# A change to a kernel

A Trainium2 kernel in raw Bass. Each change is traced through the code before it is run; then its result is given, and at the end why.

## The inputs

From the reference program:

~~~python
kernel_name = 'mk_macaron_d2_jaxref_r8_c251b0'
~~~

The reference program's inputs, by name, type and shape:

~~~text
L0_attn_hidden_states: float32 [4, 512, 128]
L0_attn_wq: float32 [128, 1024]
L0_attn_wk: float32 [128, 1024]
L0_attn_wv: float32 [128, 1024]
L0_attn_wo: float32 [1024, 128]
L0_attn_rel_emb: float32 [32, 16]
L0_ffn_W_r: float32 [128, 128]
L0_ffn_W_k: float32 [128, 128]
L0_ffn_W_v: float32 [128, 128]
L0_ffn_mu_r: float32 [128]
L0_ffn_mu_k: float32 [128]
L1_attn_Wz: float32 [128, 128]
L1_attn_bz: float32 [128]
L1_attn_Wh: float32 [128, 128]
L1_attn_bh: float32 [128]
L1_attn_gamma: float32 [128]
L1_attn_beta: float32 [128]
L1_ffn_wqkv: float32 [2, 128, 1536]
L1_ffn_q_scale: float32 [2, 64]
L1_ffn_k_scale: float32 [2, 64]
L1_ffn_wo: float32 [2, 512, 128]
L1_ffn_ln_g: float32 [2, 128]
L1_ffn_ln_b: float32 [2, 128]
L1_ffn_w1: float32 [2, 128, 682]
L1_ffn_b1: float32 [2, 682]
L1_ffn_w2: float32 [2, 341, 128]
L1_ffn_b2: float32 [2, 128]
~~~

## The kernel

This version passes the check below. Parts that the changes do not touch are left out, as marked.

~~~python
from contextlib import ExitStack
import concourse.bass as bass
from concourse import mybir
from concourse.alu_op_type import AluOpType as ALU
F32 = mybir.dt.float32
ACT = mybir.ActivationFunctionType
AX_X = mybir.AxisListType.X
P = 128
D = 128
B, T = 4, 512
NT = T // P
PADT = T + 1
LN_EPS = 1e-5
H5, DK = 16, 64
PAIRS = H5 // 2
BUCKETS = 32
BW = T + (NT - 1) * P
DELTAS = 2 * T
DEPTH, H8, INNER, WIN = 2, 8, 512, 64
KEYS = WIN + P
HID = 341
HIDP = 384
HB = HIDP // P
MASKED = -1.0e30
# ... lines 25 to 29 left out
C_B1 = C_B2 + DEPTH
# ... lines 31 to 33 left out
LA_QK, LA_V, LA_S, LA_PT, LA_O = 0, 2, 3, 5, 7
class Kernel:
    def __init__(self, nc, ctx, dram):
        self.nc, self.ctx, self.dram = nc, ctx, dram
        self.ps = ctx.enter_context(nc.psum_tensor("ps", [P, 8, 512], F32))
# ... lines 39 to 42 left out
        self.centre = self.consts[:, P:2 * P]
        self.average = self.consts[:, 2 * P:3 * P]
        self.mask = self.consts[:, 3 * P:3 * P + KEYS]
        self.rope = self.sb("rope", [P, 4, NT, DK])
        self.vec = self.sb("vec", [P, NVEC + 4])
        self.small_w = self.sb("small_w", [P, 5, P])
        self.arena = self.sb("arena", [P, 44000])
# ... lines 50 to 55 left out
    def sem(self, name):
        return self.ctx.enter_context(self.nc.semaphore(name))
    def shared(self, name):
        if name not in self.shared_sems:
            self.shared_sems[name] = self.sem(name)
        return self.shared_sems[name]
    def carve(self, *shape):
        n = 1
        for s in shape:
            n *= s
        flat = self.arena[:, self.top:self.top + n]
        self.top += n
        assert self.top <= 44000, self.top
        if len(shape) == 1:
            return flat
        names = "abcd"[:len(shape)]
        return flat.rearrange(f"p ({' '.join(names)}) -> p {' '.join(names)}",
                              **{k: v for k, v in zip(names[1:], shape[1:])})
    def vcol(self, c):
        return self.vec[:, c:c + 1]
def wait_apart(k, eng, name, sem, value):
    eng.wait_ge(sem, value)
    eng.sem_inc(k.held[name], 1)
class LayerNorm:
    def __init__(self, k, src, dst, gate, eps=LN_EPS):
        self.k, self.src, self.dst, self.gate, self.eps = k, src, dst, gate, eps
        self.n0 = B * len(k.norms)
        k.norms.append(self)
        self.centred, self.squared, self.variance, self.logged, self.rstd_ready, self.ready = (
            k.shared(f"norm_{n}") for n in ("centred", "squared", "variance", "logged", "rstd", "ready"))
# ... lines 86 to 113 left out
class ChannelMix:
# ... lines 115 to 117 left out
        self.scaled = k.shared("mix_scaled")
        self.mixed = k.shared("mix_mixed")
        self.projected = k.shared("mix_projected")
        self.gated = k.shared("mix_gated")
        self.relued = k.shared("mix_relued")
        self.squared = k.shared("mix_squared")
# ... lines 124 to 134 left out
    def act(self, act):
        k, nc = self.k, self.k.nc
        for b in range(B):
            act.wait_ge(*self.ready(b))
            for j, c in enumerate((C_MUR, C_MUK)):
                nc.scalar.activation(self.mu_h[:, j, b, :], k.y[:, b, 1:PADT], ACT.Copy,
                                     scale=k.vcol(c)).then_inc(self.scaled, 1)
# ... lines 142 to 187 left out
class MinGru:
# ... lines 189 to 191 left out
        self.gated = k.sem(f"{name}_gated")
# ... lines 193 to 212 left out
    def act(self, act):
        k, nc = self.k, self.k.nc
        for b in range(B):
            act.wait_ge(self.projected, 2 * b + 2)
            nc.scalar.activation(self.pos[:, b, :], k.ps[:, 2 * b + 1, :], ACT.Relu, bias=k.vcol(C_BH)).then_inc(self.relued, 1)
            nc.scalar.activation(self.low[:, b, :], k.ps[:, 2 * b + 1, :], ACT.Relu, bias=k.vcol(C_NBH),
                                 scale=-1.0).then_inc(self.relued, 1)
            nc.scalar.activation(self.decay[:, b, :], k.ps[:, 2 * b, :], ACT.Sigmoid, bias=k.vcol(C_NBZ),
                                 scale=-1.0).then_inc(self.gated, 1)
# ... lines 222 to 249 left out
def tiles(a):
    return a.rearrange("p (t c) -> p t c", c=P)
def reversed_tiles(a):
    return tiles(a)[:, :, ::-1]
class T5Attention:
    TILES = 2 * NT
# ... lines 256 to 258 left out
        sem = lambda n: k.sem(f"{name}_{n}")
        self.wq, self.wk, self.wv = k.carve(H5 * DK), k.carve(H5 * DK), k.carve(H5 * DK)
        self.wo = k.carve(PAIRS, P)
# ... lines 262 to 265 left out
        self.bias = k.carve(2, 2, BW)
# ... lines 267 to 286 left out
        self.scored, self.biased, self.exped = sem("scored"), sem("biased"), sem("exped")
# ... lines 288 to 290 left out
        self.done, self.last = self.added, B * PAIRS + 1
    def sp(self, sp):
# ... lines 293 to 303 left out
        rows = d["rel_rows"]
        for h in range(H5):
            shifted = bass.AP(tensor=rows.tensor, offset=h * DELTAS, ap=[[1, P], [1, BW]])
            sp.dma_start(self.bias_all[:, h, :], shifted).then_inc(self.bias_loaded, 16)
    def stage_proj(self, pool, s, pair):
# ... lines 309 to 311 left out
        for n, w in enumerate((self.wq, self.wk, self.wv)):
            last = nc.gpsimd.tensor_copy(self.wp[:, s, n, :], w[:, bass.ds(j * P, P)])
        last.then_inc(self.proj_staged, 1)
    def stage_out(self, pool, s, pair):
# ... lines 316 to 318 left out
        last = nc.gpsimd.tensor_copy(self.bias[:, s, :, :], self.bias_all[:, bass.ds(2 * j, 2), :])
# ... lines 320 to 340 left out
    def pe(self, pe):
        k, nc, ps = self.k, self.k.nc, self.k.ps
# ... lines 343 to 345 left out
        for j in range(2):
            last = nc.tensor.matmul(ps[0:H5, j, :], self.rel, self.onehot[0:BUCKETS, j * 512:(j + 1) * 512], start=True, stop=True)
# ... lines 348 to 355 left out
        def v_proj(s, n, x0):
            pe.wait_ge(self.x0_read, x0)
            for t in range(NT):
                last = nc.tensor.matmul(X0[:, t * P:(t + 1) * P], self.hid[:, s, t * P:(t + 1) * P], self.wp[:, s, 2, :],
                                        start=True, stop=True)
            last.then_inc(self.v_made, 1)
        def score(t, it):
            s, h, qt = t // 8, t % 8 // NT, t % NT
            if t % 8 == 0:
                pe.wait_ge(self.k_read, 2 * it + s + 1)
            pe.wait_ge(self.biased, 16 * it + (1 if t < 3 else t - 1))
            nc.tensor.matmul(ps[:, T5_S + t % 3, :], self.q[h * DK:(h + 1) * DK, s, qt * P:(qt + 1) * P],
                             self.kk[h * DK:(h + 1) * DK, s, :], start=True, stop=True).then_inc(self.scored, 1)
        def turn(t, it):
            pe.wait_ge(self.exped, 16 * it + t + 1)
            pe.wait_ge(self.turn_odd if t % 2 else self.turn_even, 8 * it + t // 2 + 1)
            for c in range(NT):
                last = nc.tensor.transpose(ps[:, T5_PT + t % 2, c * P:(c + 1) * P], self.e[:, t % 3, c * P:(c + 1) * P], k.ident)
            last.then_inc(self.turned, 1)
        def weigh(t, it):
# ... lines 376 to 379 left out
            for c in range(NT):
                last = nc.tensor.matmul(ps[:, T5_O, qt * P + h * DK:qt * P + (h + 1) * DK], self.pt[:, t % 2, c, :],
                                        self.v[:, s, c, h * DK:(h + 1) * DK], start=(c == 0), stop=(c == NT - 1))
            last.then_inc(self.weighted, 1)
        def turn_out(s, it, x0):
            pe.wait_ge(self.normed, 2 * it + s + 2)
            pe.wait_ge(self.x0_read, x0)
            for t in range(NT):
                last = nc.tensor.transpose(X0[:, t * P:(t + 1) * P], self.on[:, t * P:(t + 1) * P], k.ident)
            last.then_inc(self.o_turned, 1)
        def project_out(s, it, x0, kn):
            pe.wait_ge(self.x0_read, x0)
            pe.wait_ge(self.k_read, kn)
            pe.wait_ge(self.out_staged, 2 * it + s + 1)
            nc.tensor.matmul(X1, self.wos[:, s, :], self.ot, start=True, stop=True).then_inc(self.o_made, 1)
# ... lines 395 to 425 left out
    def act(self, act):
        k, nc, ps = self.k, self.k.nc, self.k.ps
# ... lines 428 to 438 left out
        def copy_v(s, n):
            act.wait_ge(self.v_made, n + 1)
            nc.scalar.activation(self.v[:, s, :, :].rearrange("p a b -> p (a b)"), X0, ACT.Copy).then_inc(self.x0_read, 1)
        def exp(t, it):
            act.wait_ge(self.biased, 16 * it + t + 2)
            if t >= 3:
                act.wait_ge(self.turned, 16 * it + t - 2)
            nc.scalar.activation(self.e[:, t % 3, :], self.neg[:, t % 2, :], ACT.Exp, bias=self.nmax[:, t:t + 1], scale=-1.0,
                                 accum_out=self.sums[:, t:t + 1]).then_inc(self.exped, 1)
# ... lines 448 to 451 left out
        def copy_out(n):
            act.wait_ge(self.o_turned, n + 1)
            nc.scalar.activation(reversed_tiles(self.ot), tiles(X0), ACT.Copy).then_inc(self.x0_read, 1)
# ... lines 455 to 476 left out
    def dve(self, dve):
        k, nc, ps = self.k, self.k.nc, self.k.ps
        for sem in (self.biased, self.turn_even, self.normed, self.added):
            dve.sem_inc(sem, 1)
        def add_bias(t, it):
# ... lines 482 to 486 left out
            wait_apart(k, dve, "dve", self.scored, 16 * it + t + 1)
            u = (NT - 1 - qt) * P
            nc.vector.tensor_tensor_reduce(out=self.neg[:, t % 2, :], in0=ps[:, T5_S + t % 3, :], in1=self.bias[:, s, h, u:u + T],
                                           scale=-1.0, scalar=3.0e38, op0=ALU.add, op1=ALU.min,
                                           accum_out=self.nmax[:, t:t + 1]).then_inc(self.biased, 1)
# ... lines 492 to 494 left out
        def normalise(s, it):
# ... lines 496 to 500 left out
            heads = lambda a: a.rearrange("p (t h d) -> p t h d", h=2, d=DK)
            each = r.rearrange("p (h t) -> p t h", h=2).unsqueeze(3).to_broadcast([P, NT, 2, DK])
            nc.vector.tensor_tensor(heads(self.on), heads(ps[:, T5_O, :]), each, ALU.mult).then_inc(self.normed, 1)
        def add_out(s, it):
            dve.wait_ge(self.o_made, 2 * it + s + 1)
            xb = k.x[:, it // 4, :]
            nc.vector.tensor_tensor(xb, ps[:, T5_X1, :], xb, ALU.add).then_inc(self.added, 1)
        with dve.Fori(0, B * PAIRS // 2) as it:
            for t in range(self.BODY):
                add_bias(t, it)
                if t >= 2 and t % 2 == 0:
                    copy_turned(t - 2, it)
                if t == 11:
                    normalise(0, it)
                if t == 13:
                    add_out(0, it)
            copy_turned(14, it)
            normalise(1, it)
            add_out(1, it)
        dve.wait_ge(self.proj_staged, B * PAIRS + 2)
        dve.wait_ge(self.out_staged, B * PAIRS + 1)
class LocalLayers:
    HEADS = 2 * H8
# ... lines 524 to 529 stand in the diff
        self.k, self.ready = k, ready
        name = f"local{use}"
        self.use = use
        sem = lambda n: k.sem(f"{name}_{n}")
        self.wqkv = k.carve(3, INNER)
        self.wo = k.carve(INNER // P, P)
        self.w1 = k.carve(2, HIDP)
        self.w2 = k.carve(HB, P)
        self.scales = k.carve(DEPTH, 2, 2, DK)
        self.lvec = k.carve(3 + 2 * HB)
        self.table = k.carve(4, NT, DK)
        self.h = k.carve(2, P)
        self.raw = k.carve(2, self.HEADS, DK)
        self.sq = k.carve(self.HEADS, DK)
        self.ss = k.carve(2, self.HEADS)
        self.ln = k.carve(2, self.HEADS)
        self.rn = k.carve(2, self.HEADS)
# ... lines 547 to 553 stand in the diff
        self.e = k.carve(4, 2 * P)
        self.sums = k.carve(H8)
        self.rsum = k.carve(H8)
        self.pt = k.carve(2, 2, 2, P)
# ... lines 558 to 572 stand in the diff
        self.cos_made, self.sin_made, self.rotated, self.normed = sem("cos_made"), sem("sin_made"), sem("rotated"), sem("normed")
        self.turned_qk = sem("turned_qk")
        self.half_scored = sem("half_scored")
        self.scored, self.biased, self.exped, self.turned = sem("scored"), sem("biased"), sem("exped"), sem("turned")
# ... lines 577 to 583 stand in the diff
    def is_done(self, b):
        return self.done, B * self.use + b + 1
    def sp(self, sp):
        d = self.k.dram
# ... lines 588 to 599 stand in the diff
        nc.gpsimd.memset(self.e[:, :, 0:WIN], 0.0).then_inc(self.zeroed, 1)
        nc.gpsimd.memset(self.z[:, :, 0:1], 0.0).then_inc(self.zeroed, 1)
        pool.wait_ge(self.zeroed, 2 * self.use + 2)
        def shift(n, l, b, i):
            s = i % 2
            if n is not None:
                wait_apart(k, pool, "pool", self.v_made, self.PROJ * l + n)
            nc.gpsimd.tensor_copy(self.h[0:D // 2, s, :], k.y[0:D // 2, b, 1 + i * P:1 + (i + 1) * P]).then_inc(self.low_made, 1)
            count = n if n is not None else i
# ... lines 609 to 617 stand in the diff
            raw = self.raw[:, i % 2, :, :]
            nc.gpsimd.tensor_tensor(self.sq, raw, raw, ALU.mult).then_inc(self.squared, 1)
        def rotate_cos(n, l, i):
            wait_apart(k, pool, "pool", self.rotated, self.ROT * l + n + 1)
            for a in range(2):
                heads = slice(a * H8, (a + 1) * H8)
                table = self.table[:, 2 * a, i, :].unsqueeze(1).to_broadcast([P, H8, DK])
                last = nc.gpsimd.tensor_tensor(self.cosp[:, heads, :], self.raw[:, i % 2, heads, :], table, ALU.mult)
            last.then_inc(self.cos_made, 1)
# ... lines 627 to 659 stand in the diff
            nc.tensor.matmul(ps[:, LA_QK + 1, :], self.h[:, i % 2, :], self.wqkv[:, 1, :], start=True, stop=True).then_inc(self.qk_made, 1)
        def project_v(n, l, i):
            pe.wait_ge(self.v_read, self.PROJ * l + n + 1)
            nc.tensor.matmul(ps[:, LA_V, :], self.h[:, i % 2, :], self.wqkv[:, 2, :], start=True, stop=True).then_inc(self.v_made, 1)
        def turn_qk(n, use, l, i):
            pe.wait_ge(self.normed, self.ROT * l + n + 1)
            pe.wait_ge(self.qk_read, self.READS * l + use + 1)
            for j in range(self.HEADS // 2):
# ... lines 668 to 689 stand in the diff
            for j in range(2):
                for c in range(0 if i > 0 else 1, 2):
                    e = self.e[:, (2 * hp + j) % 4, c * P:(c + 1) * P]
                    last = nc.tensor.transpose(ps[:, LA_PT + hp % 2, (2 * j + c) * P:(2 * j + c + 1) * P], e, k.ident)
            last.then_inc(self.turned, 1)
        def weigh(hp, m, l, i):
            pe.wait_ge(self.pt_odd if hp % 2 else self.pt_even, 2 * (self.TILES * l + m) + hp // 2 + 2)
            if hp == 0:
                pe.wait_ge(self.attended, self.TILES * l + m + 1)
            for j in range(2):
                h = 2 * hp + j
                out = O[:, h * DK:(h + 1) * DK]
                if i > 0:
                    nc.tensor.matmul(out, self.pt[:, hp % 2, j, 0, :], self.v[:, i - 1, h * DK:(h + 1) * DK], start=True, stop=False)
                last = nc.tensor.matmul(out, self.pt[:, hp % 2, j, 1, :], self.v[:, i, h * DK:(h + 1) * DK], start=(i == 0), stop=True)
            if hp == self.PAIR - 1:
                last.then_inc(self.weighted, 1)
        def turn_out(m, l):
            pe.wait_ge(self.o_normed, self.TILES * l + m + 1)
            for j in range(INNER // P):
                last = nc.tensor.transpose(O[:, j * P:(j + 1) * P], self.on[:, j * P:(j + 1) * P], k.ident)
            last.then_inc(self.o_turned, 1)
        def project_out(m, l):
            pe.wait_ge(self.o_read, self.TILES * l + m + 1)
# ... lines 714 to 734 stand in the diff
            last.then_inc(self.down_made, 1)
        with pe.Fori(0, DEPTH) as l:
            pe.wait_ge(self.attn_loaded, 32 * l + 32)
            project_q(0, 0, l, 0)
            project_k(0, l, 0)
            project_v(0, l, 0)
            project_q(1, 1, l, 1)
            project_k(1, l, 1)
            project_v(1, l, 1)
            turn_qk(0, 2, l, 0)
            with pe.Fori(0, B) as b:
# ... lines 746 to 779 stand in the diff
                up(b, l)
                down(b - 1, l)
            down(B - 1, l)
    def act(self, act):
        k, nc, ps = self.k, self.k.nc, self.k.ps
        QK = ps[:, LA_QK:LA_QK + 2, :].rearrange("p a b -> p (a b)")
        for s in (self.qk_read, self.v_read, self.pt_odd):
            act.sem_inc(s, 1)
        def copy_raw(n, l, i):
            act.wait_ge(self.qk_made, self.PROJ * l + n + 1)
            if not isinstance(n, int):
                act.wait_ge(self.rotated, self.ROT * l + n)
            nc.scalar.activation(self.raw[:, i % 2, :, :].rearrange("p h d -> p (h d)"), QK, ACT.Copy).then_inc(self.qk_read, 1)
        def copy_v(n, l, i):
            act.wait_ge(self.v_made, self.PROJ * l + n + 2)
            nc.scalar.activation(self.v[:, i, :], ps[:, LA_V, :], ACT.Copy).then_inc(self.v_read, 1)
        def invert(n, l, i):
            s = i % 2
            act.wait_ge(self.summed, self.PROJ * l + n + 2)
            nc.scalar.activation(self.ln[:, s, :], self.ss[:, s, :], ACT.Ln, scale=65536.0).then_inc(self.logged, 1)
            act.wait_ge(self.logged, self.ROT * l + n + 1)
# ... lines 801 to 807 stand in the diff
                act.wait_ge(self.biased, H8 * (self.TILES * l + m) + h + 4)
                if hp >= 2 and j == 0:
                    act.wait_ge(self.turned, self.PAIR * (self.TILES * l + m) + hp - 1)
                c = 0 if i > 0 else WIN
                nc.scalar.activation(self.e[:, h % 4, WIN + c:2 * P], self.neg[:, h, c:KEYS], ACT.Exp,
                                     bias=self.nmax[:, h:h + 1], scale=-1.0, accum_out=self.sums[:, h:h + 1]).then_inc(self.exped, 1)
        def copy_turned(hp, m, l, i):
            act.wait_ge(self.turned, self.PAIR * (self.TILES * l + m) + hp + 1)
            c = 0 if i > 0 else 1
            nc.scalar.activation(self.pt[:, hp % 2, :, c:2, :], turned_bank(ps, hp)[:, :, c:2, :], ACT.Copy).then_inc(self.pt_odd, 1)
        def copy_out(m, l):
            act.wait_ge(self.o_turned, self.TILES * l + m + 1)
            nc.scalar.activation(self.ot.rearrange("p a b -> p (a b)"), ps[:, LA_O, :], ACT.Copy).then_inc(self.o_read, 1)
        act.wait_ge(self.zeroed, 2 * self.use + 2)
        with act.Fori(0, DEPTH) as l:
            act.preload_act_table_set("natural_log_exp_and_others")
            copy_raw(0, l, 0)
            copy_v(0, l, 0)
            copy_raw(1, l, 1)
            copy_v(1, l, 1)
            invert(0, l, 0)
            copy_qk(0, l, 0)
            with act.Fori(0, B) as b:
                for i in range(NT):
# ... lines 832 to 872 stand in the diff
            ss = self.ss[:, i % 2, :]
            nc.vector.tensor_reduce(ss, self.sq, AX_X, ALU.add).then_inc(self.steps, 1)
            dve.wait_ge(self.steps, self.PROJ * l + n + 1)
            nc.vector.tensor_scalar(ss, ss, 1e-24, None, ALU.max).then_inc(self.summed, 1)
        def rotate_sin(n, l, i):
            half = DK // 2
            for a in range(2):
                heads = slice(a * H8, (a + 1) * H8)
                for c in range(2):
                    to, frm = slice(c * half, (c + 1) * half), slice((1 - c) * half, (2 - c) * half)
                    table = self.table[:, 2 * a + 1, i, to].unsqueeze(1).to_broadcast([P, H8, half])
                    last = nc.vector.tensor_tensor(self.sinp[:, heads, to], self.raw[:, i % 2, heads, frm], table, ALU.mult)
            last.then_inc(self.sin_made, 1)
        def rotate_add(n, l, i):
            dve.wait_ge(self.cos_made, self.ROT * l + n + 1)
            dve.wait_ge(self.sin_made, self.ROT * l + n + 1)
            flat = lambda a: a.rearrange("p h d -> p (h d)")
            nc.vector.tensor_tensor(flat(self.rot[:, i % 2, :, :]), flat(self.cosp), flat(self.sinp), ALU.add).then_inc(self.rotated, 1)
        def normalise_qk(n, l, i):
            dve.wait_ge(self.rotated, self.ROT * l + n + 2)
            dve.wait_ge(self.inverted, self.ROT * l + n + 1)
            rot = self.rot[:, i % 2, :, :]
            nc.vector.tensor_tensor(rot, rot, self.rn[:, i % 2, :].unsqueeze(2).to_broadcast([P, self.HEADS, DK]),
                                    ALU.mult).then_inc(self.normed, 1)
        def mask(hp, m, l, i):
            wait_apart(k, dve, "dve", self.scored, self.PAIR * (self.TILES * l + m) + hp + 1)
            for j in range(2):
                h = 2 * hp + j
                c = 0 if i > 0 else WIN
                nc.vector.tensor_tensor_reduce(out=self.neg[:, h, c:KEYS], in0=ps[:, LA_S + hp % 2, j * KEYS + c:(j + 1) * KEYS],
                                               in1=k.mask[:, c:KEYS], scale=-1.0, scalar=3.0e38, op0=ALU.add, op1=ALU.min,
                                               accum_out=self.nmax[:, h:h + 1]).then_inc(self.biased, 1)
        def copy_turned(hp, m, l, i):
            dve.wait_ge(self.turned, self.PAIR * (self.TILES * l + m) + hp + 1)
            c = 0 if i > 0 else 1
            nc.vector.tensor_copy(self.pt[:, hp % 2, :, c:2, :], turned_bank(ps, hp)[:, :, c:2, :]).then_inc(self.pt_even, 1)
        def normalise_out(m, l):
            dve.wait_ge(self.exped, H8 * (self.TILES * l + m + 1))
            nc.vector.reciprocal(self.rsum, self.sums).then_inc(self.rsummed, 1)
            dve.wait_ge(self.rsummed, self.TILES * l + m + 1)
            dve.wait_ge(self.weighted, self.TILES * l + m + 1)
            heads = lambda a: a.rearrange("p (h d) -> p h d", d=DK)
            nc.vector.tensor_tensor(heads(self.on), heads(ps[:, LA_O, :]), self.rsum.unsqueeze(2).to_broadcast([P, H8, DK]),
                                    ALU.mult).then_inc(self.o_normed, 1)
        def add_out(m, l, b, i):
# ... lines 918 to 933 stand in the diff
            normalise_qk(0, l, 0)
            sum_squares(1, l, 1)
            with dve.Fori(0, B) as b:
                for i in range(NT):
                    m = NT * b + i
                    args = (m, l, i)
                    nxt = (m + 1, l, (i + 1) % NT)
# ... lines 941 to 968 stand in the diff
    def finish(self, dve, b, l):
        k, nc = self.k, self.k.nc
        dve.wait_ge(self.down_made, B * l + b + 1)
        nc.vector.scalar_tensor_tensor(out=k.y[:, b, 1:PADT], in0=k.ps[:, 6 + b % 2, :], scalar=self.lvec[:, 2:3],
                                       in1=self.z[:, b, 1:PADT], op0=ALU.add, op1=ALU.add).then_inc(self.layer_done, 1)
def turned_bank(ps, hp):
    return ps[:, LA_PT + hp % 2, :].rearrange("p (j c t) -> p j c t", j=2, c=2)
def build(nc, dram):
    with ExitStack() as ctx:
        k = Kernel(nc, ctx, dram)
        x_loaded = [k.sem(f"x_loaded{b}") for b in range(B)]
        prepared = k.sem("prepared")
        stored = k.sem("stored")
        plan = []
        gate = lambda b: (x_loaded[b], 16)
        def norm(gate, base):
            k.top = base
            s = LayerNorm(k, lambda b: k.x[:, b, :], lambda b: k.y[:, b, 1:PADT], gate)
# ... lines 987 to 997 left out
        norm(lambda b: (t5.done, t5.last), t5.staged_to)
# ... lines 999 to 1006 left out
        with nc.Block() as block:
            @block.sync
            def _(sp):
                sp.dma_start(k.consts[:, :], dram["consts"]).then_inc(k.loaded, 16)
# ... lines 1011 to 1053 left out
def buckets_of(np):
    rel = np.arange(-(T - 1), T)
    half = BUCKETS // 2
# ... lines 1057 to 1060 left out
def shape_constants(np):
    ident = np.eye(P, dtype=np.float32)
    average = np.full((P, P), 1.0 / P, np.float32)
    q, c = np.arange(P)[:, None], np.arange(KEYS)[None, :]
    mask = np.where((c >= q) & (c <= q + WIN), 0.0, MASKED).astype(np.float32)
    consts = np.concatenate([ident, ident - average, average, mask], axis=1)
    f = np.float32
    half = np.arange(0, DK, 2, dtype=f)
# ... lines 1069 to 1073 left out
    scale = base[None, :].astype(np.float64) ** power[:, None]
    cos, sin = np.cos(freqs.astype(np.float64)), np.sin(freqs.astype(np.float64))
    two = lambda a, b: np.concatenate([a, b], axis=1)
    tables = [two(cos * scale, cos * scale) * 8.0, two(-sin * scale, sin * scale) * 8.0,
# ... lines 1078 to 1082 left out
def kernel(**inputs):
# ... lines 1084 to 1091 left out
    w1 = a["L1_ffn_w1"].reshape(DEPTH, D, 2, HID)
    vec = np.concatenate([col(a["L0_ffn_mu_r"]), col(a["L0_ffn_mu_k"]), col(a["L1_attn_bz"]), col(a["L1_attn_bh"]),
# ... lines 1094 to 1097 left out
    w2 = np.pad(a["L1_ffn_w2"], [(0, 0), (0, HIDP - HID), (0, 0)])
# ... lines 1099 to 1114 left out
    dram["rel_rows"] = nc.dram_tensor("rel_rows", (H5, DELTAS), F32, kind="Internal").ap()
# ... lines 1116 to 1119 left out
~~~

## The check

Each version is built for the chip and then run in the instruction-level simulator with its race detector on. The run must end, and the outputs must be finite and agree with the reference within bounds. A version can fail by a data race, a semaphore race, a deadlock, NaN or inf, wrong values, a read of memory that it has not written, or a refusal by the build. The simulator fills memory that was never written with NaN and refuses most reads of bytes that still belong to an earlier tile.

## Change 1, to the kernel above

~~~diff
--- before.py
+++ after.py
@@ -524,6 +524,7 @@
     TILES = B * NT
     PROJ = TILES + 2
     ROT = TILES + 1
+    SHIFTS = TILES + 3
     READS = PROJ + ROT
     PAIR = H8 // 2
     def __init__(self, k, use, ready):
@@ -547,7 +548,7 @@
         self.cosp = k.carve(self.HEADS, DK)
         self.sinp = k.carve(self.HEADS, DK)
         self.rot = k.carve(2, self.HEADS, DK)
-        self.qk = k.carve(4, self.HEADS // 2, P)
+        self.qk = k.carve(self.HEADS // 2, T)
         self.v = k.carve(4, INNER)
         self.neg = k.carve(H8, KEYS)
         self.nmax = k.carve(H8)
@@ -558,15 +559,14 @@
         self.on = k.carve(INNER)
         self.ot = k.carve(INNER // P, P)
         self.z = k.carve(B, PADT)
-        self.hs = k.carve(B, T)
         self.fsq = k.carve(B, T)
         self.frs = k.carve(B, T)
         self.hn = k.carve(B, T)
         self.gel = k.carve(HB, T)
         self.hidden = k.carve(2, HB, T)
         self.scales_loaded, self.attn_loaded, self.ffn_loaded = k.shared("local_scales_loaded"), sem("attn_loaded"), sem("ffn_loaded")
-        self.zeroed, self.tabled = k.shared("local_zeroed"), sem("tabled")
-        self.low_made, self.hs_low = sem("low_made"), sem("hs_low")
+        self.zeroed, self.tabled, self.vec_made = k.shared("local_zeroed"), sem("tabled"), sem("vec_made")
+        self.low_made = sem("low_made")
         self.h_made, self.qk_made, self.v_made = sem("h_made"), sem("qk_made"), sem("v_made")
         self.v_read, self.qk_read = sem("v_read"), sem("qk_read")
         self.squared, self.summed, self.logged, self.inverted = sem("squared"), sem("summed"), sem("logged"), sem("inverted")
@@ -577,7 +577,7 @@
         self.pt_even, self.pt_odd = sem("pt_even"), sem("pt_odd")
         self.weighted, self.rsummed, self.o_normed = sem("weighted"), sem("rsummed"), sem("o_normed")
         self.o_turned, self.o_read, self.o_made, self.attended = sem("o_turned"), sem("o_read"), sem("o_made"), sem("attended")
-        self.shifted, self.centred, self.fsquared, self.varied = sem("shifted"), sem("centred"), sem("fsquared"), sem("varied")
+        self.half_centred, self.centred, self.fsquared, self.varied = sem("half_centred"), sem("centred"), sem("fsquared"), sem("varied")
         self.flogged, self.rstd_made, self.xhat, self.scaled = sem("flogged"), sem("rstd_made"), sem("xhat"), sem("scaled")
         self.up_made, self.gelued, self.gated, self.down_made = sem("up_made"), sem("gelued"), sem("gated"), sem("down_made")
         self.layer_done, self.done, self.steps = sem("layer_done"), k.shared("local_done"), sem("steps")
@@ -588,12 +588,17 @@
         sp.wait_ge(*self.ready(B - 1))
         rows = d["scales"].rearrange("l a b d -> (l a b d)")
         sp.dma_start(self.scales.rearrange("p l a b d -> p (l a b d)"), rows.partition_broadcast(P)).then_inc(self.scales_loaded, 16)
-        with sp.Fori(0, DEPTH) as l:
-            wait_apart(self.k, sp, "sp", self.layer_done, B * l + 1)
-            sp.dma_start(self.wqkv.rearrange("p a b -> p (a b)"), d["wqkv"][bass.ds(l, 1), :, :].rearrange("l p n -> p (l n)")).then_inc(self.attn_loaded, 16)
-            sp.dma_start(self.wo, d["wlo"][bass.ds(l, 1), :, :, :].rearrange("l p a b -> p (l a) b")).then_inc(self.attn_loaded, 16)
-            sp.dma_start(self.w1, d["w1"][bass.ds(l, 1), :, :, :].rearrange("l p a b -> p (l a) b")).then_inc(self.ffn_loaded, 16)
-            sp.dma_start(self.w2, d["w2"][bass.ds(l, 1), :, :, :].rearrange("l p a b -> p (l a) b")).then_inc(self.ffn_loaded, 16)
+        def attention_weights(l):
+            sp.dma_start(self.wqkv.rearrange("p a b -> p (a b)"), d["wqkv"][l, :, :]).then_inc(self.attn_loaded, 16)
+            sp.dma_start(self.wo, d["wlo"][l, :, :, :]).then_inc(self.attn_loaded, 16)
+        attention_weights(0)
+        for l in range(DEPTH):
+            sp.wait_ge(self.layer_done, B * l + B)
+            sp.dma_start(self.w1, d["w1"][l, :, :, :]).then_inc(self.ffn_loaded, 16)
+            sp.dma_start(self.w2, d["w2"][l, :, :, :]).then_inc(self.ffn_loaded, 16)
+            if l + 1 < DEPTH:
+                sp.wait_ge(self.attended, self.TILES * (l + 1) + 1)
+                attention_weights(l + 1)
     def pool(self, pool):
         k, nc = self.k, self.k.nc
         pool.wait_ge(*self.ready(B - 1))
@@ -609,9 +614,9 @@
             if n is not None:
                 wait_apart(k, pool, "pool", self.squared, self.PROJ * l + n)
                 wait_apart(k, pool, "pool", self.cos_made, self.ROT * l + n - 1)
-            wait_apart(k, pool, "pool", self.low_made, self.PROJ * l + count + 1)
+            wait_apart(k, pool, "pool", self.low_made, self.SHIFTS * l + count + 1)
             nc.gpsimd.tensor_copy(self.h[D // 2:D, s, :], k.y[D // 2:D, b, i * P:(i + 1) * P]).then_inc(self.h_made, 1)
-            wait_apart(k, pool, "pool", self.h_made, self.PROJ * l + count + 1)
+            wait_apart(k, pool, "pool", self.h_made, self.SHIFTS * l + count + 1)
         def square(n, l, i):
             wait_apart(k, pool, "pool", self.qk_read, self.READS * l + (2 * n + 1 if n is not first else 2))
             wait_apart(k, pool, "pool", self.summed, self.PROJ * l + n + 1)
@@ -627,33 +632,26 @@
         first = 0
         with pool.Fori(0, DEPTH) as l:
             wait_apart(k, pool, "pool", self.layer_done, B * l + 1)
-            wait_apart(k, pool, "pool", self.tabled, 8 * l + 8)
             shift(None, l, 0, 0)
             shift(None, l, 0, 1)
+            wait_apart(k, pool, "pool", self.tabled, 4 * l + 4)
             square(first, l, 0)
             rotate_cos(0, l, 0)
             square(1, l, 1)
+            shift(2, l, 0, 2)
+            wait_apart(k, pool, "pool", self.layer_done, B * l + B)
             with pool.Fori(0, B) as b:
                 for i in range(NT):
                     m = NT * b + i
-                    shift(m + 2, l, b + (i + 2) // NT, (i + 2) % NT)
                     rotate_cos(m + 1, l, (i + 1) % NT)
                     square(m + 2, l, (i + 2) % NT)
-            for b in range(B):
-                wait_apart(k, pool, "pool", self.attended, self.TILES * l + NT * (b + 1) + 1)
-                if b == 0:
-                    wait_apart(k, pool, "pool", self.squared, self.PROJ * l + self.PROJ)
-                    wait_apart(k, pool, "pool", self.cos_made, self.ROT * l + self.ROT)
-                nc.gpsimd.tensor_copy(self.hs[0:D // 2, b, :], self.z[0:D // 2, b, 1:PADT]).then_inc(self.hs_low, 1)
-                wait_apart(k, pool, "pool", self.hs_low, B * l + b + 1)
-                nc.gpsimd.tensor_copy(self.hs[D // 2:D, b, :], self.z[D // 2:D, b, 0:T]).then_inc(self.shifted, 1)
-                wait_apart(k, pool, "pool", self.shifted, B * l + b + 1)
+                    shift(m + 3, l, b + (i + 3) // NT, (i + 3) % NT)
     def pe(self, pe):
         k, nc, ps = self.k, self.k.nc, self.k.ps
         O = ps[:, LA_O, :]
         pe.sem_inc(self.v_made, 1)
         def project_q(n, use, l, i):
-            pe.wait_ge(self.h_made, self.PROJ * l + n + 1)
+            pe.wait_ge(self.h_made, self.SHIFTS * l + n + 1)
             pe.wait_ge(self.qk_read, self.READS * l + use + 1)
             nc.tensor.matmul(ps[:, LA_QK, :], self.h[:, i % 2, :], self.wqkv[:, 0, :], start=True, stop=True)
         def project_k(n, l, i):
@@ -668,22 +666,18 @@
                 pair = self.rot[:, i % 2, 2 * j:2 * j + 2, :].rearrange("p a d -> p (a d)")
                 last = nc.tensor.transpose(ps[:, LA_QK + j // 4, j % 4 * P:(j % 4 + 1) * P], pair, k.ident)
             last.then_inc(self.turned_qk, 1)
-        def score(hp, m, l, i):
-            if hp == 0:
+        def score(hp, j, m, l, i):
+            if hp == 0 and j == 0:
                 pe.wait_ge(self.qk_read, self.READS * l + 2 * m + 4)
-            pe.wait_ge(self.biased, H8 * (self.TILES * l + m) + 2 * hp + 1)
-            for j in range(2):
-                rows = slice(j * DK, (j + 1) * DK)
-                c = j * KEYS
-                bank = ps[:, LA_S + hp % 2, :]
-                q = self.qk[rows, i, hp, :]
-                if i > 0:
-                    nc.tensor.matmul(bank[:, c:c + WIN], q, self.qk[rows, i - 1, self.PAIR + hp, P - WIN:P], start=True, stop=True)
-                last = nc.tensor.matmul(bank[:, c + WIN:c + KEYS], q, self.qk[rows, i, self.PAIR + hp, :], start=True, stop=True)
-                if j == 0:
-                    last.then_inc(self.half_scored, 1)
-                    pe.wait_ge(self.half_scored, self.PAIR * (self.TILES * l + m) + hp + 1)
-            last.then_inc(self.scored, 1)
+            if j == 0:
+                pe.wait_ge(self.biased, H8 * (self.TILES * l + m) + 2 * hp + 1)
+            else:
+                pe.wait_ge(self.half_scored, self.PAIR * (self.TILES * l + m) + hp + 1)
+            rows = slice(j * DK, (j + 1) * DK)
+            c = 0 if i > 0 else WIN
+            nc.tensor.matmul(ps[:, LA_S + hp % 2, j * KEYS + c:(j + 1) * KEYS], self.qk[rows, hp, i * P:(i + 1) * P],
+                             self.qk[rows, self.PAIR + hp, i * P - WIN + c:(i + 1) * P],
+                             start=True, stop=True).then_inc(self.scored if j else self.half_scored, 1)
         def turn(hp, m, l, i):
             pe.wait_ge(self.exped, H8 * (self.TILES * l + m) + 2 * hp + 2)
             pe.wait_ge(self.pt_odd if hp % 2 else self.pt_even, 2 * (self.TILES * l + m) + hp // 2 + 1)
@@ -714,21 +708,32 @@
             for j in range(INNER // P):
                 last = nc.tensor.matmul(O[:, 0:P], self.wo[:, j, :], self.ot[:, j, :], start=(j == 0), stop=(j == INNER // P - 1))
             last.then_inc(self.o_made, 1)
+        def centre_half(b, half, l):
+            rows, cols = ((slice(0, D // 2), slice(1, PADT)), (slice(D // 2, D), slice(0, T)))[half]
+            if half == 1:
+                pe.wait_ge(self.half_centred, B * l + b + 1)
+            nc.tensor.matmul(ps[:, 4 + b, :], k.centre[rows, :], self.z[rows, b, cols], start=(half == 0),
+                             stop=(half == 1)).then_inc(self.centred if half else self.half_centred, 1)
+        def vary(b, l):
+            pe.wait_ge(self.fsquared, B * l + b + 1)
+            nc.tensor.matmul(ps[:, b, :], k.average, self.fsq[:, b, :], start=True, stop=True).then_inc(self.varied, 1)
         def up(b, l):
+            pe.wait_ge(self.scaled, B * l + b + 1)
             for c in range(HB):
+                n = HB * b + c
+                if n == 0:
+                    pe.wait_ge(self.rstd_made, B * l + B)
+                if n >= 2:
+                    pe.wait_ge(self.gated, HB * B * l + n - 1)
                 for a in (1, 0):
-                    if b == 0 and c == 0 and a == 1:
-                        pe.wait_ge(self.xhat, B * l + B)
-                    if c == 0 and a == 1:
-                        pe.wait_ge(self.scaled, B * l + b + 1)
-                    if b > 0:
-                        pe.wait_ge(self.gelued if a else self.gated, HB * (B * l + b - 1) + c + 1)
-                    nc.tensor.matmul(ps[:, 2 * c + a, :], self.w1[:, a, c * P:(c + 1) * P], self.hn[:, b, :],
+                    nc.tensor.matmul(ps[:, 2 * (n % 2) + a, :], self.w1[:, a, c * P:(c + 1) * P], self.hn[:, b, :],
                                      start=True, stop=True).then_inc(self.up_made, 1)
         def down(b, l):
             pe.wait_ge(self.gated, HB * (B * l + b + 1))
-            if b >= 2:
-                pe.wait_ge(self.layer_done, B * l + b)
+            if b < 2:
+                pe.wait_ge(self.xhat, B * l + B)
+            else:
+                pe.wait_ge(self.layer_done, B * (l + 1) + b - 1)
             for c in range(HB):
                 last = nc.tensor.matmul(ps[:, 6 + b % 2, :], self.w2[:, c, :], self.hidden[:, b % 2, c, :],
                                         start=(c == 0), stop=(c == HB - 1))
@@ -746,34 +751,49 @@
                 for i in range(NT):
                     m = NT * b + i
                     args = (m, l, i)
-                    score(0, *args)
-                    score(1, *args)
+                    score(0, 0, *args)
+                    score(1, 0, *args)
+                    score(0, 1, *args)
+                    score(1, 1, *args)
+                    if i > 0:
+                        turn_out(m - 1, l)
                     project_q(m + 2, 2 * m + 3, l, (i + 2) % NT)
+                    if i > 0:
+                        project_out(m - 1, l)
+                    score(2, 0, *args)
+                    turn(0, *args)
+                    score(2, 1, *args)
                     project_k(m + 2, l, (i + 2) % NT)
-                    turn(0, *args)
-                    score(2, *args)
-                    project_v(m + 2, l, (i + 2) % NT)
                     turn(1, *args)
+                    score(3, 0, *args)
                     weigh(0, *args)
-                    score(3, *args)
+                    score(3, 1, *args)
+                    if i < NT - 1:
+                        project_v(m + 2, l, (i + 2) % NT)
                     turn(2, *args)
                     weigh(1, *args)
                     turn(3, *args)
+                    if i < NT - 1:
+                        turn_qk(m + 1, 2 * m + 4, l, (i + 1) % NT)
                     weigh(2, *args)
                     weigh(3, *args)
-                    turn_qk(m + 1, 2 * m + 4, l, (i + 1) % NT)
-                    turn_out(m, l)
-                    project_out(m, l)
+                turn_qk(m + 1, 2 * m + 4, l, 0)
+                turn_out(m, l)
+                project_v(m + 2, l, 1)
+                project_out(m, l)
             pe.wait_ge(self.qk_read, self.READS * l + self.READS + 1)
             pe.wait_ge(self.v_read, self.PROJ * l + self.PROJ + 1)
-            for b in range(B):
-                pe.wait_ge(self.shifted, B * l + b + 1)
-                if b == B - 1:
-                    pe.wait_ge(self.attended, self.TILES * l + self.TILES + 1)
-                nc.tensor.matmul(ps[:, 2 * b, :], k.centre, self.hs[:, b, :], start=True, stop=True).then_inc(self.centred, 1)
-            for b in range(B):
-                pe.wait_ge(self.fsquared, B * l + b + 1)
-                nc.tensor.matmul(ps[:, 2 * b + 1, :], k.average, self.fsq[:, b, :], start=True, stop=True).then_inc(self.varied, 1)
+            pe.wait_ge(self.attended, self.TILES * l + self.TILES + 1)
+            centre_half(0, 0, l)
+            centre_half(1, 0, l)
+            centre_half(0, 1, l)
+            centre_half(1, 1, l)
+            for b in range(2, B):
+                centre_half(b, 0, l)
+                vary(b - 2, l)
+                centre_half(b, 1, l)
+            vary(B - 2, l)
+            vary(B - 1, l)
             pe.wait_ge(self.ffn_loaded, 32 * l + 32)
             up(0, l)
             for b in range(1, B):
@@ -801,7 +821,7 @@
             nc.scalar.activation(self.rn[:, s, :], self.ln[:, s, :], ACT.Exp, scale=-0.5, bias=LN_256).then_inc(self.inverted, 1)
         def copy_qk(n, l, i):
             act.wait_ge(self.turned_qk, self.ROT * l + n + 1)
-            nc.scalar.activation(self.qk[:, i, :, :].rearrange("p h t -> p (h t)"), QK, ACT.Copy).then_inc(self.qk_read, 1)
+            nc.scalar.activation(self.qk[:, :, i * P:(i + 1) * P], tiles(QK), ACT.Copy).then_inc(self.qk_read, 1)
         def exp(hp, m, l, i):
             for j in range(2):
                 h = 2 * hp + j
@@ -832,41 +852,49 @@
                     m = NT * b + i
                     args = (m, l, i)
                     exp(0, *args)
+                    if i > 0:
+                        copy_out(m - 1, l)
+                    exp(1, *args)
                     invert(m + 1, l, (i + 1) % NT)
-                    exp(1, *args)
+                    exp(2, *args)
                     copy_raw(m + 2, l, (i + 2) % NT)
-                    exp(2, *args)
-                    copy_v(m + 2, l, (i + 2) % NT)
                     copy_turned(1, *args)
                     exp(3, *args)
+                    if i < NT - 1:
+                        copy_v(m + 2, l, (i + 2) % NT)
                     copy_turned(3, *args)
                     copy_qk(m + 1, l, (i + 1) % NT)
-                    copy_out(m, l)
-            for b in range(B):
-                act.wait_ge(self.centred, B * l + b + 1)
-                nc.scalar.activation(self.fsq[:, b, :], ps[:, 2 * b, :], ACT.Square).then_inc(self.fsquared, 1)
-            for b in range(B):
-                act.wait_ge(self.varied, B * l + b + 1)
-                nc.scalar.activation(self.frs[:, b, :], ps[:, 2 * b + 1, :], ACT.Ln, bias=LN_EPS).then_inc(self.flogged, 1)
-                act.wait_ge(self.flogged, B * l + b + 1)
-                nc.scalar.activation(self.frs[:, b, :], self.frs[:, b, :], ACT.Exp, scale=-0.5).then_inc(self.rstd_made, 1)
-            for b in range(B):
-                act.wait_ge(self.xhat, B * l + b + 1)
-                nc.scalar.activation(self.hn[:, b, :], self.hn[:, b, :], ACT.Identity, bias=self.lvec[:, 1:2],
-                                     scale=self.lvec[:, 0:1]).then_inc(self.scaled, 1)
+                copy_out(m, l)
+                copy_v(m + 2, l, 1)
+            for b in range(B + 2):
+                if b < B:
+                    act.wait_ge(self.centred, B * l + b + 1)
+                    nc.scalar.activation(self.fsq[:, b, :], ps[:, 4 + b, :], ACT.Square).then_inc(self.fsquared, 1)
+                if 1 <= b < B + 1:
+                    a = b - 1
+                    act.wait_ge(self.varied, B * l + a + 1)
+                    nc.scalar.activation(self.frs[:, a, :], ps[:, a, :], ACT.Ln, bias=LN_EPS).then_inc(self.flogged, 1)
+                    act.wait_ge(self.flogged, B * l + a + 1)
+                    nc.scalar.activation(self.frs[:, a, :], self.frs[:, a, :], ACT.Exp, scale=-0.5).then_inc(self.rstd_made, 1)
+                if b >= 2:
+                    a = b - 2
+                    act.wait_ge(self.xhat, B * l + a + 1)
+                    nc.scalar.activation(self.hn[:, a, :], self.hn[:, a, :], ACT.Identity, bias=self.lvec[:, 1:2],
+                                         scale=self.lvec[:, 0:1]).then_inc(self.scaled, 1)
             for b in range(B):
                 for c in range(HB):
                     act.wait_ge(self.up_made, 2 * HB * (B * l + b) + 2 * c + 1)
                     if b > 0:
                         act.wait_ge(self.gated, HB * (B * l + b - 1) + c + 1)
-                    nc.scalar.activation(self.gel[:, c, :], ps[:, 2 * c + 1, :], ACT.Gelu,
+                    nc.scalar.activation(self.gel[:, c, :], ps[:, 2 * ((HB * b + c) % 2) + 1, :], ACT.Gelu,
                                          bias=self.lvec[:, 3 + HB + c:4 + HB + c]).then_inc(self.gelued, 1)
     def dve(self, dve):
         k, nc, ps = self.k, self.k.nc, self.k.ps
         dve.wait_ge(*self.ready(B - 1))
         dve.wait_ge(self.scales_loaded, 16 * self.use + 16)
         dve.sem_inc(self.biased, 3)
-        for s in (self.pt_even, self.attended, self.layer_done, self.rotated, self.summed):
+        dve.sem_inc(self.layer_done, B)
+        for s in (self.pt_even, self.attended, self.rotated, self.summed):
             dve.sem_inc(s, 1)
         def sum_squares(n, l, i):
             dve.wait_ge(self.squared, self.PROJ * l + n + 1)
@@ -918,16 +946,19 @@
             dve.wait_ge(self.o_made, self.TILES * l + m + 1)
             cols = slice(1 + i * P, 1 + (i + 1) * P)
             nc.vector.tensor_tensor(self.z[:, b, cols], ps[:, LA_O, 0:P], k.y[:, b, cols], ALU.add).then_inc(self.attended, 1)
-        with dve.Fori(0, DEPTH) as l:
-            wait_apart(k, dve, "dve", self.layer_done, B * l + 1)
+        def tables(l):
             for a in range(2):
                 for s in range(2):
                     scale = self.scales[:, bass.ds(l, 1), a, s, :].to_broadcast([P, NT, DK])
                     nc.vector.tensor_tensor(self.table[:, 2 * a + s, :, :], k.rope[:, 2 * a + s, :, :], scale, ALU.mult).then_inc(self.tabled, 1)
+        tables(dve.snap(0))
+        with dve.Fori(0, DEPTH) as l:
+            wait_apart(k, dve, "dve", self.layer_done, B * l + B)
             for c, src in enumerate((C_LNG, C_LNB, C_B2)):
-                nc.vector.tensor_copy(self.lvec[:, c:c + 1], k.vec[:, bass.ds(l + src, 1)]).then_inc(self.tabled, 1)
-            nc.vector.tensor_copy(self.lvec[:, 3:3 + 2 * HB], k.vec[:, bass.ds(2 * HB * l + C_B1, 2 * HB)]).then_inc(self.tabled, 1)
-            dve.wait_ge(self.tabled, 8 * l + 8)
+                nc.vector.tensor_copy(self.lvec[:, c:c + 1], k.vec[:, bass.ds(l + src, 1)]).then_inc(self.vec_made, 1)
+            nc.vector.tensor_copy(self.lvec[:, 3:3 + 2 * HB], k.vec[:, bass.ds(2 * HB * l + C_B1, 2 * HB)]).then_inc(self.vec_made, 1)
+            dve.wait_ge(self.vec_made, 4 * l + 4)
+            dve.wait_ge(self.tabled, 4 * l + 4)
             sum_squares(0, l, 0)
             rotate_sin(0, l, 0)
             rotate_add(0, l, 0)
@@ -941,28 +972,33 @@
                     mask(0, *args)
                     mask(1, *args)
                     rotate_sin(*nxt)
+                    if i > 0:
+                        add_out(m - 1, l, b, i - 1)
+                    mask(2, *args)
                     copy_turned(0, *args)
-                    mask(2, *args)
                     rotate_add(*nxt)
+                    normalise_qk(*nxt)
                     mask(3, *args)
                     copy_turned(2, *args)
-                    normalise_qk(*nxt)
                     sum_squares(m + 2, l, (i + 2) % NT)
                     normalise_out(m, l)
-                    add_out(m, l, b, i)
+                add_out(m, l, b, NT - 1)
+            dve.wait_ge(self.cos_made, self.ROT * l + self.ROT)
+            tables((l + 1) % DEPTH)
             for b in range(B):
                 dve.wait_ge(self.rstd_made, B * l + b + 1)
-                nc.vector.tensor_tensor(self.hn[:, b, :], ps[:, 2 * b, :], self.frs[:, b, :], ALU.mult).then_inc(self.xhat, 1)
+                nc.vector.tensor_tensor(self.hn[:, b, :], ps[:, 4 + b, :], self.frs[:, b, :], ALU.mult).then_inc(self.xhat, 1)
             for b in range(B):
                 for c in range(HB):
                     dve.wait_ge(self.up_made, 2 * HB * (B * l + b) + 2 * c + 2)
                     dve.wait_ge(self.gelued, HB * (B * l + b) + c + 1)
-                    nc.vector.scalar_tensor_tensor(out=self.hidden[:, b % 2, c, :], in0=ps[:, 2 * c, :], scalar=self.lvec[:, 3 + c:4 + c],
+                    nc.vector.scalar_tensor_tensor(out=self.hidden[:, b % 2, c, :], in0=ps[:, 2 * ((HB * b + c) % 2), :], scalar=self.lvec[:, 3 + c:4 + c],
                                                    in1=self.gel[:, c, :], op0=ALU.add, op1=ALU.mult).then_inc(self.gated, 1)
                 if b >= 1:
                     self.finish(dve, b - 1, l)
             self.finish(dve, B - 1, l)
-        dve.wait_ge(self.layer_done, B * DEPTH + 1)
+        dve.wait_ge(self.layer_done, B * DEPTH + B)
+        dve.wait_ge(self.h_made, self.SHIFTS * DEPTH)
         for b in range(B):
             nc.vector.scalar_tensor_tensor(out=k.x[:, b, :], in0=k.y[:, b, 1:PADT], scalar=0.5, in1=k.x[:, b, :],
                                            op0=ALU.mult, op1=ALU.add).then_inc(self.done, 1)
~~~

### Trace

1. The diff in order.
- Constants: SHIFTS=19 beside PROJ=18, ROT=17, READS=35. `qk` becomes [8,512]; `hs` goes; semaphores `vec_made` and `half_centred` come.
- sp: Python loop; attention weights and FFN weights loaded at separate times.
- pool: `shift` runs one tile further ahead; `low_made` and `h_made` count by SHIFTS; the `hs` copies go.
- pe: score split by half and merged across tiles; turn_out and project_out delayed one tile; project_v delayed at i=3; centring on half rows, banks 4..7; variance in banks 0..3; `up` cycles banks 0..3.
- act: new order, `copy_qk` with column slices, a pipelined norm.
- dve: `layer_done` primed with 4; `tables` split from `lvec`; add_out delayed; final `h_made` wait.

2. Space and shapes. Old `qk` is 4·8·128=4096 and new is 8·512=4096; `hs` frees 2048. `tiles(QK)` is [P,8,128] and so is `self.qk[:, :, i*P:(i+1)*P]`. The j-th transpose lands at column 128j of QK, so the order agrees. Score at i=0 takes keys 0:128 into columns 64:192; at i=1 keys 64:256, 192 columns; at i=3 keys 320:512. With j=1 the output ends at column 384 of 512. Legal and within one bank.

3. Pool counts. Shifts per layer: 2+1+16=19. `shift(2)` waits `squared`≥2 (squares 0 and 1 issued) and `cos_made`≥1. In trip m, `shift(m+3)` waits `squared`≥m+3, met by square(m+2), and `cos_made`≥m+2, met by rotate_cos(m+1). At m=15, count+1=19. The h slot needs project_v(m+1), and `v_made`, primed with 1, gives exactly m+3 after it. At layer 1, `project_q(0)` waits 20, the first new shift.

4. Does the longer lookahead leave `y`? At b=3, i=1..3 the batch index is 4, tiles 0, 1, 2; the old code read index 4, tiles 0 and 1. The size and fill of `y` are in left-out lines; tile 2 of that row is the only new part. Nothing projects shift 18. The printed lines do not show a fault.

5. Layer start. `layer_done` is 4 at first. Pool at l=1 waits 5 (finish(0)), reads only `y` batch 0 in shifts 0..2, then waits 8 before `shift(m+3)` reaches batch 1. Could PE overwrite FFN banks at 5? Its projections follow `down(3)`, which waited all 12 `gated`, so banks 0..3 have been read. Bank 6, read by finish(2), is rewritten by turn(1), which follows exp, which follows a mask; the masks come behind DVE's wait for 8. Closed.

6. Scores. Calls go (0,0),(1,0),(0,1),(1,1). The Trainium skill's PSUM page says different row tiles may not write one bank at once. Score(0,1) waits `half_scored`≥1 and (1,1) waits 2; (2,1) waits 3. Bank reuse: score(2,0) waits `biased`≥5=3+2, both reads of mask(0); score(3,0) waits 7. The next tile's score(0,0) waits 9=3+6, through mask(2).

7. Does the interleaving deadlock? Trip m≥1: DVE does masks 0 and 1, rotate_sin, then add_out(m-1), needing PE project_out, needing act copy_out(m-1), which sits after exp(0), which needs mask(0) only. PE reaches turn_out after score(1,1). project_q(m+2) stands between and waits shift(m+2), issued in pool trip m-1, whose project_v(m) is older. Then score(2,*) serves mask(2), copy_turned(0) serves weigh(0), and score(3,1) follows weigh(0). DVE's normalise_qk before mask(3) needs invert, which act issues after exp(1). copy_raw(m+2) needs project_k, which PE issues before turn(1). No cycle.

8. V path. project_v(m+1) waits `v_read`≥m+2, meaning copy_v(m), and precedes weigh(0,m). At the batch edge project_v(5) follows tile 3 and waits 6, so copy_v(4) is done; project_v(6) runs in tile 4, before weigh of tile 5, and waits copy_v(5). copy_v of tile 1 at i=3 overwrites values read at i=2; its project_v comes behind those matmuls, and the skill's TensorE page has MATMULs complete in order.

9. O bank and its buffers. turn_out(m-1) waits `o_normed`≥m; project_out waits `o_read`; weigh(0,m) waits `attended`≥m+1, add_out(m-1). `sums` is read by reciprocal(m) before mask(0,m+1) frees exp(0). Counts of `qk_read`: score(m) needs 2m+4, with copy_qk(m) giving 4 at m=0; the last total is 36, the PE wait.

10. Norm stage. PE waits `attended`≥17, `qk_read`, `v_read`, so every bank is free. Half 0 uses `z` rows 0:64, columns 1:513; half 1 rows 64:128, columns 0:512, the bytes `hs` held. Start falls on half 0 and stop on half 1; the wait on `half_centred` separates the row tiles. vary(0), bank 0, between halves of bank 6 clears another bank only. Act squares 0 and 1 before it needs `varied` 1; square(2) needs centre(2,1), behind vary(0), which needs square(0). No cycle. `z` column 0 was zeroed by pool, whose `zeroed` wait precedes the first `h_made`.

11. FFN. n=0 waits all four `rstd_made`; n=2 waits `gated`≥1, n=11 waits 10: exactly n-2 finished, gelu read included. down(0) and down(1) wait four `xhat`, freeing banks 6 and 7. down(2) waits 5 at l=0 and 9 at l=1, finish(0) each time; down(3) one more. hidden[0] is rewritten at b=2 after finish(0).

12. Tables. `tabled` reaches 4, 8, 12; readers wait 4 and 8. tables(1) overwrites after `cos_made`≥17, and rotate_sin(16) finished before rotate_add(16) through `sin_made`. The final table write is followed on strict-FIFO DVE by the `done` producers. `lvec` is rewritten after `layer_done`≥8, with gelu and Identity behind it; DVE waits `vec_made`. `dve.snap(0)` and a runtime `% DEPTH` depend on the builder; no printed line refuses them.

13. Loads. attention_weights(1) waits `attended`≥17: project_out(15) and, older in PE order, all projections are done. w1 and w2 at l=1 wait 8, after every down. `attn_loaded` of layer 1 cannot start before PE passed 32. The end wait on `h_made` is 38=2·19, reached exactly.

14. Weighing. No count or bank is found wrong. The riskiest new access is the pair of half-row centring matmuls into one bank, closed by `pe.wait_ge(self.half_centred, B * l + b + 1)`; next is the row-4 read of `y`, and the register expressions, whose lines are unseen. The forecast is a pass.

Verdict before the run: it passes the check (chance of passing: 80 in 100).

### Result

The version passed the check.

## Why change 1 passed

A near version failed with a data race:

~~~text
RaceCondition: Single-core race (core 0)
WRITE(arena) without proper synchronization with prior op WRITE(arena) which is Pool instruction #396, but this WRITE is only synchronized with Pool instructions through #395.
Prior Instruction I-593 :  PL TensorCopy out=[dt.float32@arena_set+4745:[[44000, 64], [1, 128]]] in=[dt.float32@y_set:R[Pool_tmp_598][[2565, 64], [1, 128]]]  update:S[local0_low_made]++1
Current Instruction I-1786 : ACT Activation out=[dt.float32@arena_set+4608:[[44000, 128], [1, 512]]] in=[dt.float32@ps_set+1536:[[4096, 128], [1, 512]], dt.float32@vec_set+27:[[28, 128], [1, 1]], -1, 0] func=ActivationFunctionType.Relu  update:S[gru_relued]++1
~~~

From that version to this one:

~~~diff
--- before.py
+++ after.py
@@ -999,4 +999,5 @@
             self.finish(dve, B - 1, l)
         dve.wait_ge(self.layer_done, B * DEPTH + B)
+        dve.wait_ge(self.h_made, self.SHIFTS * DEPTH)
         for b in range(B):
             nc.vector.scalar_tensor_tensor(out=k.x[:, b, :], in0=k.y[:, b, 1:PADT], scalar=0.5, in1=k.x[:, b, :],
~~~

The place where this could most easily have broken is the extra lookahead. Pool now makes 1 + 2 + 16 = 19 shifts per layer, numbered 0 to 18, while the PE projects only tiles 0 to 17. In the old code all 18 shifts were consumed, so the chain from projection to `done` also covered the last write of `h`. Shift 18 has no reader, so nothing in that chain waits for it.

The arena is carved again for later stages. The near version's message shows this: a Pool TensorCopy updating `local0_low_made` writes 128 columns from 4745, and an ACT Relu updating `gru_relued` writes 512 columns from 4608. The two ranges overlap, and ACT is "only synchronized with Pool instructions through #395". The trip is not named, but it is likely shift 18 of layer 1.

The one added line, `dve.wait_ge(self.h_made, self.SHIFTS * DEPTH)`, waits for 2·19 = 38 before any `done`. Each upper-half copy is issued after Pool's wait on `low_made`, so 38 covers both halves.

The deciding rule, from the message and the code, is that every write into reused arena bytes needs a semaphore chain to the next writer on another engine, even when nobody reads the result. Chip runs of either version: not run.

The trace in hindsight. The forecast was right. Step 13 holds the deciding line: the end wait on `h_made` is 38 = 2·19. Step 4 noted "Nothing projects shift 18". The two were never joined: neither step says that the wait orders an otherwise unread write before the arena is reused, and step 14 ranks other places as riskiest. On recount one detail is too broad: step 7 places `add_out(m-1)` after `rotate_sin` in every trip m≥1, but the printed `if i > 0` leaves it out at m = 4, 8 and 12, where `add_out(m, l, b, NT - 1)` has already run after the previous batch's tiles. That does not change its finding of no cycle.

Step 4 rested on left-out lines for `y`. The message prints a `y_set` pitch of 2565 = 5·513, so index 4 exists, and the pass shows that the simulator accepts the tile 2 read. Step 12 left `dve.snap(0)` and `% DEPTH` open; the build accepted both.

To carry over. When a prefetch is made one step deeper and its last writes have no consumer, check that the stage's completion signal waits for those writes before the same arena bytes are carved for a later stage.
